# A change to a kernel

A Trainium2 kernel in raw Bass for eight cores. Each change is traced through the code before it is run; then its result is given, and at the end why.

## The inputs

From the reference program:

~~~python
kernel_name = 'mk_seq_preln_d1_jaxref_1024_432f44'
def setup_inputs(seed: int = 0):
    np.random.seed(seed)
    _w = jnp.asarray
    def _L0_attn_setup():
        import jax, jax.numpy as jnp
        import numpy as np
        B, T, D = (4, 4096, 1024)
        def _rmsnorm(y, w):
            return y * jax.lax.rsqrt(jnp.mean(y * y, axis=-1, keepdims=True) + 1e-06) * w
        key = jax.random.key(seed)
        ks = jax.random.split(key, 6)
        std = np.sqrt(2.0 / D).astype(np.float32)
        return {'x': jax.random.normal(ks[0], (B, T, D), dtype=jnp.float32), 'Wr': jax.random.normal(ks[1], (D, D), dtype=jnp.float32) * std, 'Wk': jax.random.normal(ks[2], (D, D), dtype=jnp.float32) * std, 'Wv': jax.random.normal(ks[3], (D, D), dtype=jnp.float32) * std, 'Wo': jax.random.normal(ks[4], (D, D), dtype=jnp.float32) * std, 'decay': jnp.ones((D,), dtype=jnp.float32) * 0.99, 'ln_w': jnp.ones((D,), dtype=jnp.float32)}
    _L0_attn_in = _L0_attn_setup()
    def _L0_ffn_setup():
        import jax, jax.numpy as jnp
        import numpy as np
        ALPHA = 1.0
        key = jax.random.key(seed)
        ks = jax.random.split(key, 7)
        B, S, IN, OUT = (8, 8192, 1024, 1024)
        RANK, DDIM, UDIM = (4, 100, 50)
        return {'hidden_states': jax.random.normal(ks[0], (B, S, IN), dtype=jnp.float32), 'W': jax.random.normal(ks[1], (OUT, IN), dtype=jnp.float32) * 0.02, 'b': jax.random.normal(ks[2], (OUT,), dtype=jnp.float32) * 0.02, 'lora_down': jax.random.normal(ks[3], (RANK, DDIM), dtype=jnp.float32) * 0.1, 'lora_up': jax.random.normal(ks[4], (UDIM, RANK), dtype=jnp.float32) * 0.1, 'down_aux': jax.random.normal(ks[5], (DDIM, IN), dtype=jnp.float32) * 0.03, 'up_aux': jax.random.normal(ks[6], (OUT, UDIM), dtype=jnp.float32) * 0.03}
    _L0_ffn_in = _L0_ffn_setup()
    _d = {
        "L0_attn_x": _L0_attn_in["x"],
        "L0_attn_Wr": _L0_attn_in["Wr"],
        "L0_attn_Wk": _L0_attn_in["Wk"],
        "L0_attn_Wv": _L0_attn_in["Wv"],
        "L0_attn_Wo": _L0_attn_in["Wo"],
        "L0_attn_decay": _L0_attn_in["decay"],
        "L0_attn_ln_w": _L0_attn_in["ln_w"],
        "L0_ffn_W": _L0_ffn_in["W"],
        "L0_ffn_b": _L0_ffn_in["b"],
        "L0_ffn_lora_down": _L0_ffn_in["lora_down"],
        "L0_ffn_lora_up": _L0_ffn_in["lora_up"],
        "L0_ffn_down_aux": _L0_ffn_in["down_aux"],
        "L0_ffn_up_aux": _L0_ffn_in["up_aux"],
    }
    _x0 = _d["L0_attn_x"]
    _d["L0_attn_x"] = jax.random.normal(jax.random.fold_in(jax.random.key(seed), 1), (4, 4096, 1024), dtype=_x0.dtype)
    del _x0
    return _d
~~~

## The kernel

This version passes the check below.

~~~python
import numpy as np
import contextlib
import ml_dtypes
import concourse.bass as bass
import concourse.mybir as mybir
from concourse.bass_utils import run_bass_kernel_spmd
F32 = mybir.dt.float32
BF16 = mybir.dt.bfloat16
AF = mybir.ActivationFunctionType
ALU = mybir.AluOpType
B, T, D = 4, 4096, 1024
HALF = 2048
LN_CAP = 23.025850929940457
NP, NO, NG = 16, 32, 16
def build_nc():
    nc = bass.Bass("TRN2", target_bir_lowering=False)
    def dram(name, shape, kind="ExternalInput"):
        return nc.dram_tensor(name, shape, F32, kind=kind).ap()
    x_own = dram("x_own", [HALF, D])
    x_pre = dram("x_pre", [HALF, D])
    Wk_h = dram("WkT", [8, 128, D])
    Wv_h = dram("WvT", [8, 128, D])
    Wr_h = dram("WrT", [8, 128, D])
    Wo_h = dram("WoT", [8, 128, D])
    Wf_h = dram("WfT", [8, 128, D])
    cst_h = dram("cst", [128, 24])
    b_h = dram("b_row", [1, D])
    ldT_h = dram("ldT", [100, 4])
    luT_h = dram("luT", [4, 50])
    da_h = dram("down_aux", [100, D])
    uaT_h = dram("uaT", [50, D])
    id_h = nc.dram_tensor("ident", [128, 128], BF16, kind="ExternalInput").ap()
    out_h = dram("out", [HALF, D], kind="ExternalOutput")
    with contextlib.ExitStack() as stk:
        def sb(name, shape, dtype):
            return stk.enter_context(nc.sbuf_tensor(name, shape, dtype))
        def sem(name):
            return stk.enter_context(nc.semaphore(name))
        WK = sb("WK", [128, 8192], BF16)
        WV = sb("WV", [128, 8192], BF16)
        WR = sb("WR", [128, 8192], BF16)
        WO = sb("WO", [128, 8192], BF16)
        WF = sb("WF", [128, 8192], BF16)
        lnT = sb("lnT", [128, 4 * 8 * 512], BF16)
        yT = sb("yT", [128, 2 * 8 * 512], BF16)
        ln2T = sb("ln2T", [128, 2 * 8 * 128], BF16)
        lnc = [sb(f"lnc{k}", [128, D], BF16) for k in range(4)]
        XT = [sb(f"XT{k}", [128, D], F32) for k in range(3)]
        X1 = [sb(f"X1_{k}", [128, D], F32) for k in range(3)]
        XR = [sb(f"XR{k}", [128, D], F32) for k in range(2)]
        ET = [sb(f"ET{k}", [128, 1024], F32) for k in range(2)]
        KP = sb("KP", [128, 1024], F32)
        STA = [sb(f"STA{k}", [128, 512], F32) for k in range(2)]
        TH = [sb(f"TH{k}", [128, 512], F32) for k in range(2)]
        iota = sb("iota", [128, 1024], F32)
        bb = sb("bb", [128, D], F32)
        ident = sb("ident_t", [128, 128], BF16)
        junk = sb("junk", [128, 128], F32)
        warm = sb("warm", [128, 512], BF16)
        cst = sb("cst_t", [128, 24], F32)
        e8 = sb("e8", [128, 8], F32)
        dec = sb("dec", [128, 8], F32)
        lnd = sb("lnd", [128, 8], F32)
        nld = sb("nld", [128, 8], F32)
        cE = sb("cE", [128, 8], F32)
        tb = sb("tb", [128, 4], F32)
        bpre = sb("bpre", [128, 16], F32)
        bown = sb("bown", [128, 32], F32)
        acc = sb("acc", [128, 16], F32)
        carry = sb("carry", [128, 8], F32)
        kc_ = sb("kconst", [128, 4], F32)
        bn = sb("bn", [128, 4 * 12], F32)
        mv = sb("mv", [128, 48 * 2], F32)
        ve = sb("ve", [128, 48], F32)
        rs = sb("rs", [128, 48], F32)
        nb = sb("nb", [128, 48], F32)
        ssq = sb("ssq", [128, 16], F32)
        sqe = sb("sqe", [128, 16], F32)
        inv = sb("inv", [128, 16], F32)
        ldT = sb("ldT_t", [100, 4], BF16)
        luT = sb("luT_t", [4, 50], BF16)
        PS = stk.enter_context(nc.psum_tensor("PS", [128, 8 * 512], F32))
        da = yT[0:100, 4096:5120]
        m1 = yT[0:4, 5120:6144]
        uaT = yT[0:50, 6144:7168]
        m2 = yT[0:50, 7168:8192]
        d_cst = sem("d_cst")
        d_x = [sem(f"d_x{k}") for k in range(8)]
        d_wk = [sem(f"d_wk{k}") for k in range(8)]
        d_wv = [sem(f"d_wv{k}") for k in range(8)]
        d_wr = [sem(f"d_wr{k}") for k in range(8)]
        d_wf = [sem(f"d_wf{k}") for k in range(2)]
        d_wo = [sem(f"d_wo{k}") for k in range(2)]
        d_lora = sem("d_lora")
        d_bb = sem("d_bb")
        d_id = sem("d_id")
        d_xr = [sem(f"d_xr{k}") for k in range(4)]
        d_st = [sem(f"d_st{k}") for k in range(5)]
        p_k, p_v, p_r = sem("p_k"), sem("p_v"), sem("p_r")
        p_s, p_o, p_f, p_m = sem("p_s"), sem("p_o"), sem("p_f"), sem("p_m")
        p_t, p_t2 = sem("p_t"), sem("p_t2")
        v_pro = sem("v_pro")
        v_kc = sem("v_kc")
        v_bn, v_mv, v_ve = sem("v_bn"), sem("v_mv"), sem("v_ve")
        v_bn2, v_mv2, v_ve2 = sem("v_bn2"), sem("v_mv2"), sem("v_ve2")
        v_sq = sem("v_sq")
        v_uk, v_uv = sem("v_uk"), sem("v_uv")
        v_car = sem("v_car")
        v_st, v_cc, v_y = sem("v_st"), sem("v_cc"), sem("v_y")
        v_ss, v_x1, v_oa, v_out = sem("v_ss"), sem("v_x1"), sem("v_oa"), sem("v_out")
        v_m = sem("v_m")
        a_pro = sem("a_pro")
        a_e, a_th = sem("a_e"), sem("a_th")
        a_ap, a_ev = sem("a_ap"), sem("a_ev")
        a_ap2, a_ev2 = sem("a_ap2"), sem("a_ev2")
        g_init = sem("g_init")
        g_wo = sem("g_wo")
        g_rs, g_nb, g_rs2, g_nb2 = sem("g_rs"), sem("g_nb"), sem("g_rs2"), sem("g_nb2")
        g_inv = sem("g_inv")
        block = stk.enter_context(nc.Block())
        def bank(k, n=1):
            return PS[:, k * 512:(k + n) * 512]
        def lnT_chunk(c):
            q, r = (c // 4) % 4, c % 4
            v = lnT[:, q * 4096:(q + 1) * 4096].rearrange("p (k t) -> p k t", k=8)
            return v[:, :, r * 128:(r + 1) * 128]
        def ln2T_chunk(g):
            s = g % 2
            return ln2T[:, s * 1024:(s + 1) * 1024].rearrange("p (k t) -> p k t", k=8)
        def y_tile(b, m):
            o = (b % 2) * 4096 + m * 512
            return yT[:, o:o + 512]
        def y_chunk(g, m):
            o = ((g // 4) % 2) * 4096 + m * 512 + (g % 4) * 128
            return yT[:, o:o + 128]
        def x_tile(c):
            if c < 8:
                return (XT + X1 + XR)[c]
            return XT[(c - 8) % 3]
        def x_sem(c):
            if c < 8:
                return d_x[c], 16
            return d_x[(c - 8) % 3], 16 * ((c - 8) // 3 + 2)
        def lnc_of(c):
            return lnc[c % 4] if c < 24 else lnc[c % 2]
        def turn_bank(c):
            k = (1, 5, 3, 7)[c % 4] if c < 8 else 6 + c % 2 if c < 23 else 1
            return bank(k).bitcast(BF16)
        def turns_of(n):
            return {3: (8, 9), 4: (10,), 5: (11,), 6: (12,), 7: (13, 14), 8: (15,),
                    }.get(n, (7 + n,) if n > 8 else ())
        def own_chunk(i):
            if i == 0:
                return 23
            return 24 + i // 2 if i < 16 and i % 2 == 1 else None
        def e_own(i):
            s = i % 4
            return ET[s // 2][:, (s % 2) * 512:(s % 2 + 1) * 512]
        def kp_own(i):
            return KP[:, (i % 2) * 512:(i % 2 + 1) * 512]
        def o_bank(g):
            return 6 if g in (13, 15) else 2
        def f_bank(g):
            return {13: 2, 15: 6}.get(g, 4)
        def sq_place(g):
            return bank(4 if g <= 12 else 0)[:, 0:128]
        def x1_of(g):
            return {14: XT[2], 15: KP}.get(g, X1[g % 3])
        def xr_of(g):
            return XT[g - 14] if g >= 14 else XR[g % 2]
        def xr_sem(g):
            return (d_xr[g - 12], 16) if g >= 14 else (d_xr[g % 2], 16 * (g // 2 + 1))
        def st_sem(g):
            return d_st[g - 11] if g >= 14 else d_st[g % 3]
        wf_stage = (X1[0], X1[1])
        wo_stage = (X1[2], XR[1])
        def sync_program(e):
            def x_load(c):
                src = x_pre if c < 16 else x_own
                r = c % 16
                e.dma_start(out=x_tile(c)[:], in_=src[r * 128:(r + 1) * 128, :]
                            ).then_inc(x_sem(c)[0], 16)
            def x_next(c):
                e.wait_ge(a_ap, c - 3 if c < 11 else c - 2)
                x_load(c)
            def residual(g):
                if g == 1:
                    e.wait_ge(g_wo, 8)
                elif 2 <= g < 14:
                    e.wait_ge(v_x1, g - 1)
                elif g >= 14:
                    e.wait_ge(a_ap, 32)
                e.dma_start(out=xr_of(g)[:], in_=x_own[g * 128:(g + 1) * 128, :]
                            ).then_inc(xr_sem(g)[0], 16)
            def store(g):
                e.wait_ge(v_out, g + 1)
                e.dma_start(out=out_h[g * 128:(g + 1) * 128, :], in_=x1_of(g)[:]
                            ).then_inc(st_sem(g), 16)
            e.dma_start(out=cst[:], in_=cst_h).then_inc(d_cst, 16)
            x_load(0)
            e.dma_start(out=ident[:], in_=id_h).then_inc(d_id, 16)
            x_load(2)
            e.wait_ge(d_x[0], 16)
            x_load(4)
            e.wait_ge(d_x[2], 16)
            x_load(6)
            for c in range(8, 28):
                x_next(c)
            residual(0)
            x_next(28)
            residual(1)
            for c in range(29, 32):
                x_next(c)
            for g in range(12):
                residual(g + 2)
                if g >= 1:
                    store(g - 1)
                if g in (6, 7):
                    residual(g + 8)
            for g in range(11, 15):
                store(g)
            for j in range(2):
                cols = slice(j * 512, (j + 1) * 512)
                e.wait_ge(v_out, 16 + j)
                e.dma_start(out=out_h[15 * 128:16 * 128, cols], in_=x1_of(15)[:, cols]
                            ).then_inc(st_sem(15), 16)
            e.wait_ge(d_st[0], 16 * 5)
            e.wait_ge(d_st[1], 16 * 5)
            e.wait_ge(d_st[2], 16 * 4)
            e.wait_ge(d_st[3], 16)
            e.wait_ge(d_st[4], 32)
        def tensor_program(e):
            def block_ready(q):
                e.wait_ge(a_ev, 4 * q + 4)
            def turn(c):
                e.wait_ge(a_ap, c + 1)
                if c == 0:
                    e.wait_ge(d_id, 16)
                if 4 <= c < 8:
                    e.wait_ge(a_ev, c - 3)
                elif 8 <= c < 23:
                    e.wait_ge(v_uv, 2)
                    e.wait_ge(a_ev, c - 1)
                elif c == 23:
                    e.wait_ge(v_uk, 16)
                else:
                    e.wait_ge(a_ev, c)
                    if c >= 29:
                        e.wait_ge(a_ev2, c - 29)
                for k in range(8):
                    ins = e.transpose(turn_bank(c)[:, k * 128:(k + 1) * 128],
                                      lnc_of(c)[:, k * 128:(k + 1) * 128], ident[:])
                ins.then_inc(p_t, 1)
            def turn_second(g):
                e.wait_ge(a_ap2, g + 1)
                e.wait_ge(a_ev, min(30 + g, 32))
                if g >= 1:
                    e.wait_ge(a_ev2, g)
                src = lnc[2 + g % 2]
                for k in range(8):
                    ins = e.transpose(bank(1).bitcast(BF16)[:, k * 128:(k + 1) * 128],
                                      src[:, k * 128:(k + 1) * 128], ident[:])
                ins.then_inc(p_t2, 1)
            def proj_half(psum, W, m, q, h):
                for kc in range(8):
                    o = (q % 4) * 4096 + kc * 512 + h * 256
                    ins = e.matmul(psum[:, h * 256:(h + 1) * 256],
                                   W[:, m * 1024 + kc * 128:m * 1024 + (kc + 1) * 128],
                                   lnT[:, o:o + 256], start=(kc == 0), stop=(kc == 7))
                return ins
            def proj(psum, W, m, q):
                for kc in range(8):
                    o = (q % 4) * 4096 + kc * 512
                    ins = e.matmul(psum, W[:, m * 1024 + kc * 128:
                                           m * 1024 + (kc + 1) * 128],
                                   lnT[:, o:o + 512], start=(kc == 0), stop=(kc == 7))
                return ins
            def k_bank(n):
                return 2 * (n % 2)
            def v_bank(n):
                return 6 if n == 1 else 4
            e.wait_ge(v_kc, 3)
            for _ in range(24):
                e.matmul(bank(0), warm[:, 0:128], warm[:], start=True, stop=True)
            turn(0)
            turn(1)
            turn(2)
            e.wait_ge(a_ev, 2)
            e.wait_ge(d_wk[0], 16)
            proj_half(bank(0), WK, 0, 0, 0)
            e.wait_ge(d_wv[0], 16)
            proj_half(bank(4), WV, 0, 0, 0)
            turn(3)
            turn(4)
            e.wait_ge(a_ev, 4)
            proj_half(bank(0), WK, 0, 0, 1)
            proj_half(bank(4), WV, 0, 0, 1)
            turn(5)
            e.wait_ge(d_wk[1], 16)
            proj(bank(2), WK, 1, 0)
            turn(6)
            e.wait_ge(d_wv[1], 16)
            proj(bank(6), WV, 1, 0)
            turn(7)
            e.wait_ge(a_ev, 6)
            proj_half(bank(1), WK, 0, 1, 0)
            proj_half(bank(5), WV, 0, 1, 0)
            e.wait_ge(a_ev, 8)
            proj_half(bank(1), WK, 0, 1, 1).then_inc(p_k, 1)
            proj_half(bank(5), WV, 0, 1, 1).then_inc(p_v, 1)
            proj(bank(3), WK, 1, 1).then_inc(p_k, 1)
            proj(bank(7), WV, 1, 1).then_inc(p_v, 1)
            for n in range(2, NP):
                blk, m = n // 8, n % 8
                if n < 8:
                    e.wait_ge(d_wk[m], 16)
                if n == 8:
                    block_ready(2)
                e.wait_ge(v_uk, n - 1)
                proj(bank(k_bank(n)), WK, m, 2 * blk)
                if n == 8:
                    for c in turns_of(n):
                        turn(c)
                    e.wait_ge(v_uv, n)
                    proj(bank(v_bank(n)), WV, m, 2 * blk)
                    block_ready(3)
                proj(bank(k_bank(n) + 1), WK, m, 2 * blk + 1).then_inc(p_k, 1)
                if n < 8:
                    e.wait_ge(d_wv[m], 16)
                if n != 8:
                    for c in turns_of(n):
                        turn(c)
                    e.wait_ge(v_uv, 1 if n == 2 else n)
                    proj(bank(v_bank(n)), WV, m, 2 * blk)
                proj(bank(v_bank(n) + 1), WV, m, 2 * blk + 1).then_inc(p_v, 1)
            def low_rank(k):
                pair = 2 if k % 2 == 0 else 4
                if k == 0:
                    e.wait_ge(v_uk, 16)
                    e.wait_ge(d_lora, 64)
                elif k == 1:
                    e.wait_ge(v_uv, 16)
                    e.wait_ge(v_m, 1)
                elif k == 2:
                    e.wait_ge(v_m, 2)
                else:
                    e.wait_ge(v_m, k - 1)
                for j in range(2):
                    cols = slice(j * 512, (j + 1) * 512)
                    if k == 0:
                        ins = e.matmul(bank(pair + j)[0:4, :], ldT[:], da[:, cols],
                                       start=True, stop=True)
                    elif k == 1:
                        ins = e.matmul(bank(pair + j)[0:50, :], luT[:], m1[:, cols],
                                       start=True, stop=True)
                    else:
                        kc = k - 2
                        ins = e.matmul(bank(pair + j),
                                       m2[:, kc * 128:(kc + 1) * 128],
                                       uaT[:, cols], start=True, stop=True)
                ins.then_inc(p_m, 1)
            def squares(g):
                e.wait_ge(v_y, 8 * (g // 4) + 8)
                if g == 0:
                    e.wait_ge(v_m, 10)
                elif 2 <= g <= 12:
                    e.wait_ge(v_oa, g - 1)
                elif g >= 13:
                    e.wait_ge(a_th, NO)
                    e.wait_ge(v_ss, g)
                for m in range(8):
                    ins = e.matmul(sq_place(g), y_chunk(g, m), y_chunk(g, m),
                                   start=(m == 0), stop=(m == 7))
                ins.then_inc(p_s, 1)
            def out_proj(g):
                if g == 0:
                    e.wait_ge(g_wo, 8)
                    e.wait_ge(v_m, 10)
                elif g == 13:
                    e.wait_ge(v_uv, 16 + NO)
                elif g >= 14:
                    e.wait_ge(v_x1, g - 1)
                else:
                    e.wait_ge(v_x1, g)
                o = o_bank(g)
                for m in range(8):
                    for j in range(2):
                        ins = e.matmul(bank(o + j), y_chunk(g, m),
                                       WO[:, m * 1024 + j * 512:
                                          m * 1024 + (j + 1) * 512],
                                       start=(m == 0), stop=(m == 7))
                ins.then_inc(p_o, 1)
            def ffn(g):
                e.wait_ge(a_ev2, g + 1)
                if g in (13, 15):
                    e.wait_ge(v_x1, g + 1 if g == 15 else 15)
                elif g == 14:
                    e.wait_ge(v_oa, 13)
                elif g >= 1:
                    e.wait_ge(v_oa, g)
                if g <= 11:
                    e.wait_ge(v_ss, g + 2)
                o = f_bank(g)
                def product(m, j):
                    return e.matmul(bank(o + j), ln2T_chunk(g)[:, m, :],
                                    WF[:, m * 1024 + j * 512:m * 1024 + (j + 1) * 512],
                                    start=(m == 0), stop=(m == 7))
                if g < 15:
                    for m in range(8):
                        product(m, 0)
                        ins = product(m, 1)
                    ins.then_inc(p_f, 1)
                else:
                    for j in range(2):
                        for m in range(8):
                            ins = product(m, j)
                        ins.then_inc(p_f, 1)
            for i in range(NO):
                b, m = i // 8, i % 8
                if m == 0:
                    block_ready(4 + b)
                e.wait_ge(v_uk, 16 + i)
                if i == 0:
                    e.wait_ge(a_ev, 23)
                proj(bank(6), WK, m, 4 + b).then_inc(p_k, 1)
                if own_chunk(i) is not None:
                    turn(own_chunk(i))
                if i >= 1:
                    e.wait_ge(v_uv, 16 + i)
                proj(bank(7), WV, m, 4 + b).then_inc(p_v, 1)
                if b == 0:
                    e.wait_ge(d_wr[m], 16)
                if i >= 1:
                    e.wait_ge(a_th, i)
                proj(bank(0), WR, m, 4 + b).then_inc(p_r, 1)
                if b == 0:
                    for k in ((0,), (1,), (2,), (3,), (4,), (5,), (6, 7), (8, 9))[m]:
                        low_rank(k)
                elif m % 2 == 1:
                    g = (b - 1) * 4 + m // 2
                    if g >= 1:
                        turn_second(g - 1)
                    squares(g)
                    out_proj(g)
                    if g >= 1:
                        ffn(g - 1)
            squares(12)
            out_proj(12)
            turn_second(11)
            squares(13)
            out_proj(13)
            ffn(11)
            squares(14)
            out_proj(14)
            turn_second(12)
            squares(15)
            out_proj(15)
            turn_second(13)
            ffn(12)
            turn_second(14)
            ffn(13)
            turn_second(15)
            ffn(14)
            ffn(15)
        def vector_program(e):
            def stats(c):
                s, n = x_sem(c)
                e.wait_ge(s, n)
                o = (c % 4) * 12
                x = x_tile(c)
                if c >= 4:
                    e.wait_ge(v_mv, c - 3)
                e.bn_stats(bn[:, o:o + 6], x[:, 0:512]).then_inc(v_bn, 1)
                e.bn_stats(bn[:, o + 6:o + 12], x[:, 512:1024]).then_inc(v_bn, 1)
                e.wait_ge(v_bn, 2 * c + 2)
                e.bn_aggr(mv[:, 2 * c:2 * c + 2], bn[:, o:o + 12]).then_inc(v_mv, 1)
                e.wait_ge(v_mv, c + 1)
                e.tensor_scalar_add(ve[:, c:c + 1], mv[:, 2 * c + 1:2 * c + 2], 1e-5
                                    ).then_inc(v_ve, 1)
            e.memset(kc_[:, 0:1], LN_CAP).then_inc(v_kc, 1)
            e.memset(kc_[:, 2:3], -0.5).then_inc(v_kc, 1)
            e.memset(warm[:], 0.0).then_inc(v_kc, 1)
            for c in range(5):
                stats(c)
            e.wait_ge(a_pro, 1)
            e.tensor_scalar_add(e8[:], e8[:], 1.0).then_inc(v_pro, 1)
            e.wait_ge(v_pro, 1)
            e.reciprocal(dec[:], e8[:]).then_inc(v_pro, 1)
            e.wait_ge(v_pro, 2)
            e.tensor_scalar_max(dec[:], dec[:], 1e-7).then_inc(v_pro, 1)
            for b in range(4):
                e.tensor_scalar_add(tb[:, b:b + 1], cst[:, 17:18], 512.0 * b
                                    ).then_inc(v_pro, 1)
            for c in range(5, 8):
                stats(c)
            e.wait_ge(a_pro, 2)
            e.tensor_scalar_mul(nld[:], lnd[:], -1.0).then_inc(v_pro, 1)
            e.tensor_scalar_mul(bpre[:, 0:8], lnd[:], 2047.0).then_inc(v_pro, 1)
            e.tensor_scalar_mul(bpre[:, 8:16], lnd[:], 1023.0).then_inc(v_pro, 1)
            e.wait_ge(v_pro, 10)
            for b in range(4):
                e.tensor_scalar(bown[:, 8 * b:8 * b + 8], lnd[:], tb[:, b:b + 1],
                                LN_CAP, ALU.mult, ALU.add).then_inc(v_pro, 1)
            for n in range(NP):
                m = n % 8
                e.wait_ge(p_k, n + 1)
                e.wait_ge(a_e, n + 1)
                if n == 0:
                    e.wait_ge(a_pro, 3)
                if n >= 1:
                    e.wait_ge(v_uv, n)
                e.scalar_tensor_tensor(KP[:], ET[n % 2][:], cE[:, m:m + 1],
                                       bank(2 * (n % 2), 2), ALU.min, ALU.mult
                                       ).then_inc(v_uk, 1)
                stats(8 + n)
                e.wait_ge(p_v, n + 1)
                e.wait_ge(v_uk, n + 1)
                e.scalar_tensor_tensor(KP[:], KP[:], 1.0, bank(6 if n == 1 else 4, 2),
                                       ALU.mult, ALU.mult,
                                       accum_out=acc[:, n:n + 1]).then_inc(v_uv, 1)
            e.wait_ge(v_uv, 16)
            e.tensor_add(carry[:], acc[:, 0:8], acc[:, 8:16]).then_inc(v_car, 1)
            e.wait_ge(v_car, 1)
            e.tensor_scalar(carry[:], carry[:], cst[:, 16:17], None, ALU.mult
                            ).then_inc(v_car, 1)
            def low_rank(k):
                pair = 2 if k % 2 == 0 else 4
                e.wait_ge(p_m, k + 1)
                if k == 0:
                    e.tensor_copy(m1, bank(pair, 2)[0:4, :]).then_inc(v_m, 1)
                elif k == 1:
                    e.tensor_copy(m2, bank(pair, 2)[0:50, :]).then_inc(v_m, 1)
                else:
                    kc = k - 2
                    e.wait_ge(d_wf[kc % 2], 16 * (kc // 2 + 1))
                    e.tensor_tensor(WF[:, kc * 1024:(kc + 1) * 1024],
                                    wf_stage[kc % 2][:], bank(pair, 2), ALU.add
                                    ).then_inc(v_m, 1)
            def gate(i):
                b, m = i // 8, i % 8
                e.wait_ge(a_th, i + 1)
                e.wait_ge(v_st, i + 1)
                if b >= 2:
                    e.wait_ge(p_o, 4 * (b - 1))
                e.scalar_tensor_tensor(y_tile(b, m), TH[i % 2][:], 1.0,
                                       STA[i % 2][:], ALU.add, ALU.mult
                                       ).then_inc(v_y, 1)
                e.tensor_copy(carry[:, m:m + 1], STA[i % 2][:, 511:512]
                              ).then_inc(v_cc, 1)
            def sum_squares(g):
                e.wait_ge(p_s, g + 1)
                if g == 0:
                    e.wait_ge(d_id, 16)
                e.scalar_tensor_tensor(
                    junk[:], sq_place(g), 1.0,
                    ident[:], ALU.mult, ALU.mult,
                    accum_out=ssq[:, g:g + 1]).then_inc(v_ss, 1)
                e.wait_ge(v_ss, g + 1)
                e.tensor_scalar(sqe[:, g:g + 1], ssq[:, g:g + 1], 1.0 / 1024.0, 4e-6,
                                ALU.mult, ALU.add).then_inc(v_sq, 1)
            def residual(g):
                e.wait_ge(p_o, g + 1)
                e.wait_ge(g_inv, g + 1)
                s, n = xr_sem(g)
                e.wait_ge(s, n)
                if 3 <= g < 14:
                    e.wait_ge(d_st[g % 3], 16 * (g // 3))
                x1 = x1_of(g)
                e.scalar_tensor_tensor(x1[:], bank(o_bank(g), 2), inv[:, g:g + 1],
                                       xr_of(g)[:], ALU.mult, ALU.add
                                       ).then_inc(v_x1, 1)
                o = (g % 4) * 12
                e.wait_ge(v_x1, g + 1)
                e.bn_stats(bn[:, o:o + 6], x1[:, 0:512]).then_inc(v_bn2, 1)
                e.bn_stats(bn[:, o + 6:o + 12], x1[:, 512:1024]).then_inc(v_bn2, 1)
                e.wait_ge(v_bn2, 2 * g + 2)
                e.bn_aggr(mv[:, 64 + 2 * g:66 + 2 * g], bn[:, o:o + 12]
                          ).then_inc(v_mv2, 1)
                e.wait_ge(v_mv2, g + 1)
                e.tensor_scalar_add(ve[:, 32 + g:33 + g], mv[:, 65 + 2 * g:66 + 2 * g],
                                    1e-5).then_inc(v_ve2, 1)
            def finish(g):
                x1 = x1_of(g)
                e.wait_ge(p_f, g + 1)
                e.wait_ge(a_ap2, g + 1)
                e.tensor_tensor(x1[:], x1[:], bank(f_bank(g), 2), ALU.add
                                ).then_inc(v_oa, 1)
                e.wait_ge(v_oa, g + 1 if g < 14 else 16)
                if g == 0:
                    e.wait_ge(d_bb, 16)
                e.tensor_tensor(x1[:], x1[:], bb[:], ALU.add).then_inc(v_out, 1)
            def finish_last():
                x1 = x1_of(15)
                e.wait_ge(a_ap2, 16)
                e.tensor_tensor(x1[:], x1[:], bb[:], ALU.add).then_inc(v_oa, 1)
                finish(14)
                for j in range(2):
                    cols = slice(j * 512, (j + 1) * 512)
                    e.wait_ge(p_f, 16 + j)
                    e.tensor_tensor(x1[:, cols], x1[:, cols], bank(f_bank(15) + j),
                                    ALU.add).then_inc(v_out, 1)
            done = 0
            for i in range(NO):
                b, m = i // 8, i % 8
                e.wait_ge(p_k, 16 + i + 1)
                e.wait_ge(a_e, 16 + i + 1)
                e.scalar_tensor_tensor(kp_own(i), e_own(i), 1.0, bank(6),
                                       ALU.min, ALU.mult).then_inc(v_uk, 1)
                if i > done:
                    gate(done)
                    done += 1
                e.wait_ge(p_v, 16 + i + 1)
                e.wait_ge(v_uk, 16 + i + 1)
                e.tensor_tensor(kp_own(i), kp_own(i), bank(7), ALU.mult
                                ).then_inc(v_uv, 1)
                e.wait_ge(v_uv, 16 + i + 1)
                if b == 0:
                    e.wait_ge(v_car, 2)
                else:
                    e.wait_ge(v_cc, i - 7)
                e.tensor_tensor_scan(out=STA[i % 2][:],
                                     data0=dec[:, m:m + 1].to_broadcast([128, 512]),
                                     data1=kp_own(i), initial=carry[:, m:m + 1],
                                     op0=ALU.mult, op1=ALU.add).then_inc(v_st, 1)
                if b == 0:
                    for k in ((0,), (1,), (2,), (3,), (4,), (5,), (6, 7), (8, 9))[m]:
                        low_rank(k)
                if b <= 1 and m % 2 == 0:
                    stats(24 + i // 2)
                if b >= 1 and m % 2 == 1:
                    g = (b - 1) * 4 + m // 2
                    sum_squares(g)
                    gate(done)
                    done += 1
                    residual(g)
                    if g >= 1:
                        finish(g - 1)
            sum_squares(12)
            residual(12)
            sum_squares(13)
            residual(13)
            finish(11)
            sum_squares(14)
            residual(14)
            sum_squares(15)
            residual(15)
            finish(12)
            finish(13)
            finish_last()
        def scalar_program(e):
            def x_load(c):
                e.dma_start(out=x_tile(c)[:], in_=x_pre[c * 128:(c + 1) * 128, :]
                            ).then_inc(x_sem(c)[0], 16)
            def staging_free(c):
                if c >= 4:
                    e.wait_ge(p_t, c - 3 if c < 26 else c - 1)
            def normalise(c):
                e.wait_ge(g_nb, c + 1)
                staging_free(c)
                e.activation(out=lnc_of(c)[:], in_=x_tile(c)[:], func=AF.Identity,
                             bias=nb[:, c:c + 1], scale=rs[:, c:c + 1]
                             ).then_inc(a_ap, 1)
            def evacuate(c):
                e.wait_ge(p_t, c + 1)
                if c >= 16:
                    e.wait_ge(p_v, 8 if c < 24 else 16)
                e.activation(out=lnT_chunk(c),
                             in_=turn_bank(c).rearrange("p (k t) -> p k t", k=8),
                             func=AF.Copy).then_inc(a_ev, 1)
            def decay_prefix(n):
                blk, m = n // 8, n % 8
                if n >= 2:
                    e.wait_ge(v_uk, n - 1)
                e.activation(out=ET[n % 2][:], in_=iota[:], func=AF.Exp,
                             scale=nld[:, m:m + 1],
                             bias=bpre[:, n:n + 1]).then_inc(a_e, 1)
            def decay_own(i):
                m = i % 8
                if i < 4:
                    e.wait_ge(v_uk, 15 + i // 2)
                else:
                    e.wait_ge(v_uk, 16 + i - 3)
                e.activation(out=e_own(i), in_=iota[:, 0:512], func=AF.Exp,
                             scale=lnd[:, m:m + 1],
                             bias=bown[:, i:i + 1]).then_inc(a_e, 1)
            def tanh(i):
                e.wait_ge(p_r, i + 1)
                if i >= 2:
                    e.wait_ge(v_y, i - 1)
                e.activation(out=TH[i % 2][:], in_=bank(0), func=AF.Tanh, scale=0.5
                             ).then_inc(a_th, 1)
            def normalise_second(g):
                e.wait_ge(g_nb2, g + 1)
                if g < 2:
                    e.wait_ge(p_t, 23 + g)
                else:
                    e.wait_ge(p_t2, g - 1)
                k = 32 + g
                e.activation(out=lnc[2 + g % 2][:], in_=x1_of(g)[:],
                             func=AF.Identity, bias=nb[:, k:k + 1],
                             scale=rs[:, k:k + 1]).then_inc(a_ap2, 1)
            def evacuate_second(g):
                e.wait_ge(p_t2, g + 1)
                if g >= 2:
                    e.wait_ge(p_f, g - 1)
                e.activation(out=ln2T_chunk(g),
                             in_=bank(1).bitcast(BF16).rearrange("p (k t) -> p k t", k=8),
                             func=AF.Copy).then_inc(a_ev2, 1)
            x_load(1)
            x_load(3)
            e.wait_ge(v_kc, 1)
            e.activation(out=kc_[:, 1:2], in_=kc_[:, 0:1], func=AF.Exp
                         )
            e.wait_ge(d_x[1], 16)
            x_load(5)
            normalise(0)
            for c in range(1, 8):
                normalise(c)
                if c == 1:
                    x_load(7)
                evacuate(c - 1)
                if c == 2:
                    e.wait_ge(d_cst, 16)
                    e.activation(out=e8[:], in_=cst[:, 0:8], func=AF.Exp, scale=-1.0
                                 ).then_inc(a_pro, 1)
                if c == 5:
                    e.wait_ge(v_pro, 3)
                    e.activation(out=lnd[:], in_=dec[:], func=AF.Ln
                                 ).then_inc(a_pro, 1)
                    e.wait_ge(a_pro, 2)
                    e.activation(out=cE[:], in_=lnd[:], func=AF.Exp, scale=2047.0,
                                 bias=kc_[:, 0:1]).then_inc(a_pro, 1)
            evacuate(7)
            e.wait_ge(g_init, 1)
            e.wait_ge(v_pro, 10)
            decay_prefix(0)
            decay_prefix(1)
            for n in range(NP):
                if n == 8:
                    evacuate(15)
                normalise(8 + n)
                if n + 2 < NP:
                    decay_prefix(n + 2)
                if n != 8:
                    for c in turns_of(n):
                        evacuate(c)
            e.wait_ge(v_pro, 14)
            decay_own(0)
            decay_own(1)
            for i in range(NO):
                b, m = i // 8, i % 8
                if own_chunk(i) is not None:
                    evacuate(own_chunk(i))
                tanh(i)
                if m % 2 == 1 and i >= 11:
                    evacuate_second((b - 1) * 4 + m // 2 - 1)
                if m % 2 == 0 and i >= 10:
                    normalise_second((i - 10) // 2)
                if i + 2 < NO:
                    decay_own(i + 2)
                if b <= 1 and m % 2 == 0:
                    normalise(24 + i // 2)
            normalise_second(11)
            evacuate_second(11)
            normalise_second(12)
            normalise_second(13)
            evacuate_second(12)
            evacuate_second(13)
            normalise_second(14)
            evacuate_second(14)
            normalise_second(15)
            evacuate_second(15)
        def gpsimd_program(e):
            def rsqrt_first(c):
                e.wait_ge(v_ve, c + 1)
                if c == 0:
                    e.wait_ge(v_kc, 2)
                e.tensor_tensor(rs[:, c:c + 1], ve[:, c:c + 1], kc_[:, 2:3], ALU.pow
                                ).then_inc(g_rs, 1)
                e.wait_ge(g_rs, c + 1)
                e.tensor_scalar(nb[:, c:c + 1], mv[:, 2 * c:2 * c + 1],
                                rs[:, c:c + 1], -1.0, ALU.mult, ALU.mult
                                ).then_inc(g_nb, 1)
            def rsqrt_gate(g):
                e.wait_ge(v_sq, g + 1)
                e.tensor_tensor(inv[:, g:g + 1], sqe[:, g:g + 1], kc_[:, 2:3], ALU.pow
                                ).then_inc(g_inv, 1)
            def rsqrt_second(g):
                c = 32 + g
                e.wait_ge(v_ve2, g + 1)
                e.tensor_tensor(rs[:, c:c + 1], ve[:, c:c + 1], kc_[:, 2:3], ALU.pow
                                ).then_inc(g_rs2, 1)
                e.wait_ge(g_rs2, g + 1)
                e.tensor_scalar(nb[:, c:c + 1], mv[:, 2 * c:2 * c + 1],
                                rs[:, c:c + 1], -1.0, ALU.mult, ALU.mult
                                ).then_inc(g_nb2, 1)
            def weights(dst, src, m, s):
                e.dma_start(out=dst[:, m * 1024:(m + 1) * 1024], in_=src[m]
                            ).then_inc(s[m], 16)
            e.wait_ge(d_x[0], 16)
            weights(WK, Wk_h, 0, d_wk)
            weights(WV, Wv_h, 0, d_wv)
            rsqrt_first(0)
            weights(WK, Wk_h, 1, d_wk)
            rsqrt_first(1)
            weights(WV, Wv_h, 1, d_wv)
            rsqrt_first(2)
            e.iota(iota[:], pattern=[[1, 1024]], base=0, channel_multiplier=0,
                   allow_small_or_imprecise_dtypes=True).then_inc(g_init, 1)
            for m in range(2, 7):
                rsqrt_first(m + 1)
                weights(WK, Wk_h, m, d_wk)
                weights(WV, Wv_h, m, d_wv)
            weights(WK, Wk_h, 7, d_wk)
            weights(WV, Wv_h, 7, d_wv)
            def wf_load(kc):
                if kc >= 2:
                    e.wait_ge(v_m, 2 + kc - 1)
                e.dma_start(out=wf_stage[kc % 2][:], in_=Wf_h[kc]
                            ).then_inc(d_wf[kc % 2], 16)
            def wo_load(kc):
                if kc >= 2:
                    e.wait_ge(g_wo, kc - 1)
                e.dma_start(out=wo_stage[kc % 2][:], in_=Wo_h[kc]
                            ).then_inc(d_wo[kc % 2], 16)
            e.dma_start(out=ldT[:], in_=ldT_h).then_inc(d_lora, 16)
            e.dma_start(out=luT[:], in_=luT_h).then_inc(d_lora, 16)
            e.dma_start(out=da, in_=da_h).then_inc(d_lora, 16)
            e.dma_start(out=uaT, in_=uaT_h).then_inc(d_lora, 16)
            e.wait_ge(a_ap, 8)
            for c in range(8, 24):
                rsqrt_first(c)
                if 14 <= c < 22:
                    weights(WR, Wr_h, c - 14, d_wr)
                if 15 <= c < 23:
                    wo_load(c - 15)
                if c >= 16:
                    kc = c - 16
                    e.wait_ge(d_wo[kc % 2], 16 * (kc // 2 + 1))
                    if kc == 0:
                        e.wait_ge(d_cst, 16)
                    e.tensor_scalar(WO[:, kc * 1024:(kc + 1) * 1024],
                                    wo_stage[kc % 2][:], cst[:, 8 + kc:9 + kc], None,
                                    ALU.mult).then_inc(g_wo, 1)
            wf_load(0)
            wf_load(1)
            e.dma_start(out=bb[:], in_=b_h.broadcast_to((128, D))).then_inc(d_bb, 16)
            rsqrt_first(24)
            rsqrt_first(25)
            wf_load(2)
            wf_load(3)
            rsqrt_first(26)
            wf_load(4)
            wf_load(5)
            rsqrt_first(27)
            wf_load(6)
            wf_load(7)
            rsqrt_first(28)
            for g in range(16):
                rsqrt_gate(g)
                rsqrt_second(g)
                if g < 3:
                    rsqrt_first(29 + g)
        block.sync(sync_program)
        block.tensor(tensor_program)
        block.vector(vector_program)
        block.scalar(scalar_program)
        block.gpsimd(gpsimd_program)
    return nc
_nc_cache = None
def kernel(**inputs):
    global _nc_cache
    def arr(name):
        return np.ascontiguousarray(np.asarray(inputs[name], dtype=np.float32))
    def by_feature(w):
        return np.ascontiguousarray(
            w.reshape(8, 128, 8, 128).transpose(0, 3, 2, 1).reshape(8, 128, D))
    def by_row(w):
        return np.ascontiguousarray(w.T.reshape(8, 128, D))
    x = arr("L0_attn_x")
    shared = {
        "WkT": by_feature(arr("L0_attn_Wk")),
        "WvT": by_feature(arr("L0_attn_Wv")),
        "WrT": by_feature(arr("L0_attn_Wr")),
        "WoT": by_row(arr("L0_attn_Wo")),
        "WfT": by_row(arr("L0_ffn_W")),
        "b_row": arr("L0_ffn_b").reshape(1, D),
        "ldT": np.ascontiguousarray(arr("L0_ffn_lora_down").T),
        "luT": np.ascontiguousarray(arr("L0_ffn_lora_up").T),
        "down_aux": arr("L0_ffn_down_aux"),
        "uaT": np.ascontiguousarray(arr("L0_ffn_up_aux").T),
        "ident": np.eye(128, dtype=ml_dtypes.bfloat16),
    }
    decay8 = arr("L0_attn_decay").reshape(8, 128).T
    lnw8 = arr("L0_attn_ln_w").reshape(8, 128).T
    if _nc_cache is None:
        _nc_cache = build_nc()
    nc = _nc_cache
    in_maps = []
    for cid in range(8):
        b, h = cid // 2, cid % 2
        cst = np.zeros((128, 24), np.float32)
        cst[:, 0:8] = decay8
        cst[:, 8:16] = lnw8
        cst[:, 16] = float(h)
        cst[:, 17] = float(h * HALF)
        in_maps.append(dict(
            shared, cst=cst,
            x_own=np.ascontiguousarray(x[b, h * HALF:(h + 1) * HALF]),
            x_pre=np.ascontiguousarray(x[b, 0:HALF])))
    res = run_bass_kernel_spmd(nc, in_maps, core_ids=list(range(8)))
    out = np.empty((B, T, D), np.float32)
    for cid in range(8):
        b, h = cid // 2, cid % 2
        out[b, h * HALF:(h + 1) * HALF] = res.results[cid]["out"]
    return out
~~~

## The check

Each version is built for the chip and then run in the instruction-level simulator with its race detector on. The run must end, and the outputs must be finite and agree with the reference within bounds. A version can fail by a data race, a semaphore race, a deadlock, NaN or inf, wrong values, a read of memory that it has not written, or a refusal by the build. The simulator fills memory that was never written with NaN and refuses most reads of bytes that still belong to an earlier tile.

## Change 1, to the kernel above

~~~diff
--- before.py
+++ after.py
@@ -117,6 +117,7 @@
         g_wo = sem("g_wo")
         g_rs, g_nb, g_rs2, g_nb2 = sem("g_rs"), sem("g_nb"), sem("g_rs2"), sem("g_nb2")
         g_inv = sem("g_inv")
+        g_out = sem("g_out")
         block = stk.enter_context(nc.Block())
         def bank(k, n=1):
             return PS[:, k * 512:(k + n) * 512]
@@ -193,7 +194,10 @@
                 e.dma_start(out=xr_of(g)[:], in_=x_own[g * 128:(g + 1) * 128, :]
                             ).then_inc(xr_sem(g)[0], 16)
             def store(g):
-                e.wait_ge(v_out, g + 1)
+                if g < 12:
+                    e.wait_ge(g_out, g + 1)
+                else:
+                    e.wait_ge(v_out, g - 11)
                 e.dma_start(out=out_h[g * 128:(g + 1) * 128, :], in_=x1_of(g)[:]
                             ).then_inc(st_sem(g), 16)
             e.dma_start(out=cst[:], in_=cst_h).then_inc(d_cst, 16)
@@ -221,7 +225,7 @@
                 store(g)
             for j in range(2):
                 cols = slice(j * 512, (j + 1) * 512)
-                e.wait_ge(v_out, 16 + j)
+                e.wait_ge(v_out, 4 + j)
                 e.dma_start(out=out_h[15 * 128:16 * 128, cols], in_=x1_of(15)[:, cols]
                             ).then_inc(st_sem(15), 16)
             e.wait_ge(d_st[0], 16 * 5)
@@ -423,11 +427,11 @@
                 if i == 0:
                     e.wait_ge(a_ev, 23)
                 proj(bank(6), WK, m, 4 + b).then_inc(p_k, 1)
-                if own_chunk(i) is not None:
-                    turn(own_chunk(i))
                 if i >= 1:
                     e.wait_ge(v_uv, 16 + i)
                 proj(bank(7), WV, m, 4 + b).then_inc(p_v, 1)
+                if own_chunk(i) is not None:
+                    turn(own_chunk(i))
                 if b == 0:
                     e.wait_ge(d_wr[m], 16)
                 if i >= 1:
@@ -585,9 +589,9 @@
                 e.wait_ge(a_ap2, g + 1)
                 e.tensor_tensor(x1[:], x1[:], bank(f_bank(g), 2), ALU.add
                                 ).then_inc(v_oa, 1)
+                if g < 12:
+                    return
                 e.wait_ge(v_oa, g + 1 if g < 14 else 16)
-                if g == 0:
-                    e.wait_ge(d_bb, 16)
                 e.tensor_tensor(x1[:], x1[:], bb[:], ALU.add).then_inc(v_out, 1)
             def finish_last():
                 x1 = x1_of(15)
@@ -606,6 +610,8 @@
                 e.wait_ge(a_e, 16 + i + 1)
                 e.scalar_tensor_tensor(kp_own(i), e_own(i), 1.0, bank(6),
                                        ALU.min, ALU.mult).then_inc(v_uk, 1)
+                if b <= 1 and m % 2 == 0:
+                    stats(24 + i // 2)
                 if i > done:
                     gate(done)
                     done += 1
@@ -625,8 +631,6 @@
                 if b == 0:
                     for k in ((0,), (1,), (2,), (3,), (4,), (5,), (6, 7), (8, 9))[m]:
                         low_rank(k)
-                if b <= 1 and m % 2 == 0:
-                    stats(24 + i // 2)
                 if b >= 1 and m % 2 == 1:
                     g = (b - 1) * 4 + m // 2
                     sum_squares(g)
@@ -736,14 +740,11 @@
             decay_prefix(0)
             decay_prefix(1)
             for n in range(NP):
-                if n == 8:
-                    evacuate(15)
-                normalise(8 + n)
+                for c in turns_of(n):
+                    evacuate(c)
                 if n + 2 < NP:
                     decay_prefix(n + 2)
-                if n != 8:
-                    for c in turns_of(n):
-                        evacuate(c)
+                normalise(8 + n)
             e.wait_ge(v_pro, 14)
             decay_own(0)
             decay_own(1)
@@ -785,6 +786,12 @@
                 e.wait_ge(v_sq, g + 1)
                 e.tensor_tensor(inv[:, g:g + 1], sqe[:, g:g + 1], kc_[:, 2:3], ALU.pow
                                 ).then_inc(g_inv, 1)
+            def bias(g):
+                e.wait_ge(v_oa, g + 1)
+                if g == 0:
+                    e.wait_ge(d_bb, 16)
+                x1 = x1_of(g)
+                e.tensor_tensor(x1[:], x1[:], bb[:], ALU.add).then_inc(g_out, 1)
             def rsqrt_second(g):
                 c = 32 + g
                 e.wait_ge(v_ve2, g + 1)
@@ -859,6 +866,8 @@
             for g in range(16):
                 rsqrt_gate(g)
                 rsqrt_second(g)
+                if 1 <= g <= 12:
+                    bias(g - 1)
                 if g < 3:
                     rsqrt_first(29 + g)
         block.sync(sync_program)
~~~

### Trace

1. Hunks in order.
 - New semaphore `g_out`.
 - `store(g)` waits on `g_out` for g < 12, else on `v_out` at g-11. The halves of chunk 15 wait for 4+j instead of 16+j.
 - Tensor, own loop: `turn(own_chunk(i))` (PSUM bank 1, `p_t`) moves from before the `WV` product to after it.
 - `finish(g)` returns after the `v_oa` increment for g < 12, dropping the `bb` add, its `v_out` increment and the `d_bb` wait.
 - Vector: `stats(24 + i // 2)` moves up, ahead of `gate(done)` and the scan.
 - Scalar prefix loop: now evacuates `turns_of(n)`, then `decay_prefix(n+2)`, then `normalise(8+n)`.
 - GpSimd: new `bias(g)` on X1 and `bb`, called as `bias(g - 1)` for `1 <= g <= 12`, between `rsqrt_second(g)` and `rsqrt_first(29+g)`.

2. `v_out` numbering. Only `finish(12)`, `finish(13)`, `finish(14)` and the two halves now increment it. The vector order is `finish(12)`, `finish(13)`, then `finish_last`, which calls `finish(14)` before the halves, so the counts are 1, 2, 3, then 4 and 5. `store(12)` waits 1, `store(13)` waits 2, `store(14)` waits 3, and the halves wait 4 and 5. The numbers agree. `g_out` counts bias(0) to bias(11) in order, and `store(g)` waits g+1, which also agrees.

3. `v_oa` numbering. `finish(0)` to `finish(13)` give 14, `finish_last` gives 15, `finish(14)` gives 16, as its wait expects. The early return sits after the increment, so the tensor waits on `v_oa` keep their values.

4. Tensor move. At i = 0 `proj(bank(7), WV, ...)` has no `v_uv` wait, then `turn(23)` waits `a_ap` 24 and `v_uk` 16. Scalar `evacuate(23)` waits `p_t` 24 and comes before `tanh(0)`; nothing before `turn(23)` on tensor needs that evacuation, since `a_ev` 23 covers chunks 0 to 22. At i = 1 the `WV` product waits `v_uv` 17, given by vector i = 0, which needs only `p_k` 17, `p_v` 17 and earlier things; `turn(24)` then needs `normalise(24)` from scalar i = 0. At i = 15 `turn(31)` needs `normalise(31)` of scalar i = 14. Bank 1 serves only turns in this phase, and each turn waits for the earlier evacuations.

5. `stats` move. At i = 0 `stats(24)` waits for the x load, issued after `a_ap` 22, already reached in the prefix loop. At i = 12 `stats(30)` waits on the load released by `a_ap` 28, that is `normalise(27)` at scalar i = 6. At i = 14 `stats(31)` needs `a_ap` 29, `normalise(28)` at scalar i = 8. None depends on the gate now placed behind it. The bn slots are guarded by the `v_mv` wait, and `residual` completes its own aggregation through `v_mv2` before vector goes on.

6. Scalar prefix order. At n = 3 `evacuate(8)` and `evacuate(9)` need `normalise(8)` and `normalise(9)`, done at n = 0 and 1. At n = 7, chunk 14 was normalised at n = 6; at n = 8, chunk 15 at n = 7; at n = 15, chunk 22 at n = 14. `normalise(23)` needs `p_t` 20, the turn of chunk 19 at n = 12. `decay_prefix(n+2)` waits `v_uk` n+1, which uses `a_e` n+1 from two trips earlier. Could the moved evacuation starve the vector? The turn at trip n follows only the K products of trip n, which need `v_uk` n-1. No cycle.

7. `bias` operands. X1, `bb` and the result are float32 in SBUF, which GpSimd may access; its lack of PSUM access does not matter here. `bias(0)` waits `d_bb` 16 before reading `bb`, and that DMA precedes it on GpSimd. Vector's later reads of `bb` in g >= 12 have no direct `d_bb` wait any more. They come after `residual(14)`, whose store-independent chain passes `g_inv` increments; bias(0) comes before `rsqrt_gate(2)` on the same engine, whose `g_inv` vector observes. The X1 slot is rewritten by `residual(g+3)`, which waits `d_st` for the store, itself behind `g_out`. Memory order is therefore covered.

8. `bias` as a blocking wait on the GpSimd queue. The engine's program is in order, and `bias(g-1)` waits `v_oa` g before `rsqrt_gate(g+1)` may issue. Does vector deliver `finish(g-1)` before it needs `g_inv` g+2?
 - First trip: GpSimd g = 1 stops at `bias(0)` for `v_oa` 1. Vector at i = 11 runs `residual(1)` (needs `g_inv` 2, already given) and then `finish(0)`. That needs `p_f` 1 from `ffn(0)`, which needs `a_ev2` 1, from `rsqrt_second(0)`. It is delivered. `rsqrt_first(30)` follows, and `normalise(30)` is only needed at scalar i = 12.
 - Middle trip: GpSimd g = 6 waits `v_oa` 6. Vector runs `residual(6)` and `finish(5)` at one i, before `residual(7)`. Delivered.
 - Trip g = 11: `bias(10)` waits `v_oa` 11; vector i = 31 runs `residual(11)` and `finish(10)`. Delivered.
 - Trip g = 12: `rsqrt_gate(12)`, `rsqrt_second(12)`, then `bias(11)` waits `v_oa` 12, which only `finish(11)` brings.

9. The vector tail reads:
 `sum_squares(12)`, `residual(12)`, `sum_squares(13)`, `residual(13)`, `finish(11)`.
 Here the rhythm changes: `finish(11)` stands after `residual(13)`, not after `residual(12)`. `residual(13)` executes `e.wait_ge(g_inv, g + 1)` with g = 13, so 14. By then GpSimd has issued `rsqrt_gate(0)` to `rsqrt_gate(12)`, which makes 13. The 14th is `rsqrt_gate(13)`, in trip g = 13, after `bias(11)`.

10. Is there any other source? `g_inv` is incremented only in `rsqrt_gate`, and `v_oa` only in `finish` and `finish_last`, both later on the vector queue. So vector waits for `g_inv` 14 with `v_oa` at 11, and GpSimd waits for `v_oa` 12 with `g_inv` at 13. Neither depends on timing. In the earlier code GpSimd had no wait on `v_oa`, so this order was harmless there.

11. Weighing. Steps 2 to 7 leave no race or wrong count. Step 9 gives a cycle between VectorE and GpSimd that every schedule reaches at g = 12 and 13. The forecast is that the run stops there, with chunks 11 to 15 unstored.

Verdict before the run: it deadlocks (chance of passing: 2 in 100).

### Result

The version deadlocked.

~~~text
DeadlockException: Deadlock detected!
simulate(): machine quiescent with 5 timeline(s) still parked — deadlock:
  Core 0: PL waits for DVE, DVE waits for PL.
  Core 0: PL is stuck at I-4890 (EventSemaphore, just before kernel.py:794): v_oa (Sem175) is 11 and must be >= 12. DVE I-4057 (TensorTensor, kernel.py:590) would add 1, but comes 13 instructions after I-4044, where DVE is stuck; 4 more instructions would add to it.
  Core 0: DVE is stuck at I-4044 (EventSemaphore, just before kernel.py:573): g_inv (Sem191) is 13 and must be >= 14. PL I-4893 (TensorTensor, kernel.py:787) would add 1, but comes 3 instructions after I-4890, where PL is stuck; 2 more instructions would add to it.
  Core 0: ACT is stuck at I-4560 (EventSemaphore, just before kernel.py:703): g_nb2 (Sem190) is 13 and must be >= 14. PL I-4897 (TensorScalarPtr, kernel.py:801) would add 1, but comes 7 instructions after I-4890, where PL is stuck; 2 more instructions would add to it.
  Core 0: PE is stuck at I-2817 (EventSemaphore, just before kernel.py:376): v_ss (Sem173) is 14 and must be >= 15. DVE I-4059 (TensorScalarPtr, kernel.py:558) would add 1, but comes 15 instructions after I-4044, where DVE is stuck; 1 more instruction would add to it.
  Core 0: SP is stuck at I-155 (EventSemaphore, just before kernel.py:201): g_out (Sem192) is 11 and must be >= 12. PL I-4891 (TensorTensor, kernel.py:794) would add 1, but comes 1 instruction after I-4890, where PL is stuck.
~~~

## Trying a fix

Step 9 found it: PL parks in `bias(11)` with `v_oa` 11 of 12, while DVE parks in `residual(13)` with `g_inv` 13 of 14. `residual(13)` precedes `finish(11)`, so `rsqrt_gate(13)` must precede `bias(11)`; moving that one call keeps the add on GpSimd.

~~~diff
--- before.py
+++ after.py
@@ -867,6 +867,6 @@
                 rsqrt_gate(g)
                 rsqrt_second(g)
-                if 1 <= g <= 12:
-                    bias(g - 1)
+                if 1 <= g <= 11 or g == 13:
+                    bias(min(g - 1, 11))
                 if g < 3:
                     rsqrt_first(29 + g)
~~~

`rsqrt_gate(13)` now raises `g_inv` to 14 before GpSimd waits for `v_oa` 12, so `residual(13)` and then `finish(11)` can run. `rsqrt_gate(14)` follows, before `residual(14)` needs it. `g_out` still counts 1 to 12 in order, and no later residual rewrites `X1[2]`. The remaining risk is a race past the stuck points that the deadlock hid, such as in the indirect `d_bb` ordering; the recount finds none. Chance of passing: 90 in 100.

The patched version passed the check.

The pass confirms that `bias(11)` behind `rsqrt_second(13)` cures the deadlock, though the patched version was not run on a chip. All twelve adds stay on GpSimd and no wait is added; only the last add comes later in that queue. By recount, `finish(11)` ahead of `sum_squares(13)` would be another place to mend, untested. The moved turns, statistics and evacuations passed together, so none is proven alone.

## Why change 1 failed

The rule is that each engine's stream blocks in order at its waits, so two engines that each hold the other's next increment behind a wait never move; it comes from the code and the message. The tail order also stands in the passing kernel, where GpSimd had no `v_oa` wait at all. A chip would hang too (not run): the Trainium skill's page on debugging hangs lists an unsatisfiable set of semaphore waits as a cause.

The trace in hindsight. Step 9 decided it, by seeing that `finish(11)` stands after `residual(13)`; step 10 closed the cycle by finding no other source of either count.

One sentence of step 7 is too wide: `residual(g+3)` rewrites the X1 slot behind a `d_st` wait only up to g = 10. For g = 11, `residual(14)` writes `XT[2]` without such a wait and nothing rewrites `X1[2]`, so the step's conclusion stands. Step 6 says that the turn at trip n follows only the K products of that trip; on the tensor queue it also follows the V products of trip n-1, which need `v_uv` n-1 (only 1 at n = 3), and `turn` itself waits for `v_uv` 2 from chunk 8 to chunk 22; none of this makes a cycle.

The first result bears out step 8 as far as `bias(10)`. The `v_out` numbering of step 2, 1 to 3 and then 4 and 5, was not reached there; the patched version keeps it and passed with it. The moves in steps 4, 5 and 6 remain in the patched version too. No step rested on left-out lines.

To carry over. When work that waits on another engine is put into an in-order queue feeding that engine, recount both semaphores trip by trip into the unrolled tail, where the consumer's order of calls may differ from the loop's.
